# A change to a kernel

A Trainium2 kernel in raw Bass. Each change is traced through the code before it is run; then its result is given, and at the end why.

## The inputs

From the reference program:

~~~python
kernel_name = 'mk_pixart_seq_d1_seqx_r2_338e10'
~~~

The reference program's inputs, by name, type and shape:

~~~text
x: float32 [1, 4096, 512]
ctx_1024: float32 [1, 3202, 512]
cond_1024: float32 [1, 512]
L0_xcond_Wq: float32 [512, 512]
L0_xcond_bq: float32 [512]
L0_xcond_Wkv: float32 [512, 1024]
L0_xcond_bkv: float32 [1024]
L0_xcond_Wp: float32 [512, 512]
L0_xcond_bp: float32 [512]
L0_xcond_Wss_q: float32 [512, 1024]
L0_xcond_bss_q: float32 [1024]
L0_xcond_Wss_kv: float32 [512, 1024]
L0_xcond_bss_kv: float32 [1024]
~~~

## The kernel

This version passes the check below. Parts that the changes do not touch are left out, as marked.

~~~python
from contextlib import ExitStack
import concourse.bass as bass
from concourse import mybir
P = 128
F32 = mybir.dt.float32
I32 = mybir.dt.int32
ALU = mybir.AluOpType
ACT = mybir.ActivationFunctionType
AX_X = mybir.AxisListType.X
AX_XY = mybir.AxisListType.XY
RMAX = bass.bass_isa.ReduceOp.max
ds = bass.ds
# ... lines 13 to 16 left out
def cross_attention(nc, x, ctx, cond, Wq, bq, Wkv, bkv, Wp, bp, Wss_q, bss_q, Wss_kv, bss_kv, out):
    _, LQ, H = x.shape
    LKV = ctx.shape[1]
    DH = H // NH
    FT = H // P
    HG = P // DH
    NG = NH // HG
    QB = 512
    HB = QB // 2
    NB = LQ // QB
    TPB = QB // P
    NT = LKV // P
    TAIL = LKV - NT * P
    CT = 5
    NC = NT // CT
    KB = -(-LKV // QB)
    RING = 3
    PR = 5
    ADDS = NT - 1
    UNITS = NG * NB
    SCALE = float(DH) ** -0.5
    LT = P + TAIL
    assert DH == 32 and HG == 4 and NG == 4 and TAIL * HG <= 32 and NT % PR == 0 and NT % CT == 0
    assert LKV - (KB - 1) * QB == LT and KB == NB - 1 and KB % 2 == 1 and NT == 25
# ... lines 41 to 59 left out
    def rows_of(h):
        return slice(h * DH, (h + 1) * DH)
    def halves_of(half):
        return slice(half * HB, (half + 1) * HB)
    def attention():
        with ExitStack() as st:
# ... lines 66 to 72 left out
            qs = sb("qs", [P, NG, QB])
            xt = sb("xt", [P, FT, QB])
            xin = sb("xin", [P, TPB, H])
            ks = sb("ks", [P, NT * P])
# ... lines 77 to 117 left out
            pt = [part(i).rearrange("p (h q) -> p h q", h=HG) for i in range(PR)]
# ... lines 119 to 139 left out
            bank = st.enter_context(nc.psum_tensor("bank", [P, 8, 512], F32))
# ... lines 141 to 175 left out
            s_ready = sem("s_ready")
            e_done = sem("e_done")
# ... lines 178 to 180 left out
            job_taken = sem("job_taken")
# ... lines 182 to 212 left out
            def mod_cols(row, c):
                half = row[:, c // 2 * H:(c // 2 + 1) * H].rearrange("p (r t f) -> p t r f", r=HG, t=FT)
                return half[:, 2 * (c % 2):2 * (c % 2) + 2, :, :]
            def stage(b):
                return (4, 0) if b == NB - 1 else ((b - 1) % 4, (b - 1) // 4)
# ... lines 218 to 236 left out
            def q_cols(m, i):
                return slice(OUT_CUTS[i], OUT_CUTS[i + 1])
            def q_last(b, m):
                return "q", b, m, q_parts(m) - 1
            def schedule():
                jobs = []
                for b in range(NB):
                    for g in range(NG):
# ... lines 245 to 250 left out
                                jobs.extend(("y", b - 2, TPB - 1, i) for i in range(3))
                        else:
                            if b > 0:
                                jobs.extend(("y", b - 1, g - 1, i) for i in range(3))
                            if b + 1 < NB:
                                jobs.extend(("q", b + 1, g - 1, i) for i in range(q_parts(g - 1)))
                            elif g == NG - 1:
                                jobs.extend(("y", b - 1, g, i) for i in range(3))
                        jobs.extend(("o", u, half) for half in range(2))
                jobs.append(("l", UNITS - 1))
                return jobs
            JOBS = schedule()
            JOB = {job: n for n, job in enumerate(JOBS)}
            DONE = {job: n for n, job in enumerate(job for job in JOBS if job[0] != "o")}
            def o_bank(u):
                return 6 + u % 2
            def side_bank(u):
                return 7 - u % 2
            def add_of(t):
                return max(t - 1, 1) if t < 2 or t > 3 else 2
            def added(u):
                return (ADDS - 1) * u
            FOLDS = P // DH
            def items(u):
                return 2 * NT * u
            def y_cols(j, i):
                return slice(OUT_CUTS[i], OUT_CUTS[i + 1])
            def y_last(b, j):
                return "y", b, j, 2
            x_items = 2 * NT + 1
            x_kt = kt[:, 0, 0:HG * TAIL]
            x_vt = silu_w[0:TAIL * HG, :, :].rearrange("p a b -> p (a b)")
            x_qs = [qs[:, i, :] for i in range(2)]
            x_tail = [p_tail[0:TAIL * HG, :], qs[0:TAIL * HG, 2, :]]
            x_o = o_all[:, 0, :]
# ... lines 286 to 294 left out
            x_ring, x_ops, x_lps = bank[:, 0:2 * RING, :], bank[:, 6, :], bank[:, 7, :]
# ... lines 296 to 332 left out
            class Unit:
                def __init__(self, G, half, par):
                    self.G, self.par = G, par
                    self.b = 2 * half + par
                    self.u = G * NB + self.b
                    self.use = G * (NB // 2) + half
            def scores_done(U, n):
                return U.u * x_items + n + 1
            def units(eng):
                with eng.Fori(0, NG) as g:
                    with eng.Fori(0, NB // 2) as half:
                        for par in range(2):
                            yield g, Unit(g, half, par)
            def exact_blocks(eng):
                with eng.Fori(0, NB // 2) as i:
                    yield i, 0, 2 * i
                    yield i, 1, 2 * i + 1
            def exact_sync(sp):
# ... lines 351 to 353 left out
                def load_keys(g):
                    sp.wait_ge(x_o_ready, START + g * NB)
                    for c in range(NC):
                        keys = slice(c * CT * P, (c + 1) * CT * P)
                        sp.dma_start(ks[:, keys], k_dram[ds(g * P, P), keys]).then_inc(x_k_in, 16)
                        sp.dma_start(vg[:, c * CT:(c + 1) * CT, :],
                                     v_dram[keys, ds(g * P, P)].rearrange("(t p) n -> p t n", p=P)).then_inc(x_k_in, 16)
                    for h in range(HG):
                        sp.dma_start(x_kt[rows_of(h), h * TAIL:(h + 1) * TAIL],
# ... lines 363 to 372 left out
                with sp.Fori(0, NG) as g:
                    load_keys(g)
                    with sp.Fori(0, NB // 2) as half:
                        for par in range(2):
                            U = Unit(g, half, par)
# ... lines 378 to 386 left out
                for i, par, b in exact_blocks(sp):
# ... lines 388 to 390 left out
                    for j in range(HG):
                        src = r_dram[:, cols].rearrange("(g j) q -> j g q", j=HG)[j:j + 1, :, :]
                        sp.dma_start(e_r[par][rows_of(j), :, :], src.broadcast_to([DH, NG, QB])).then_inc(x_or_in[par], 16)
                    sp.wait_ge(x_y_ready, START + TPB * (b - 1))
                    sp.dma_start(e_x[par], x2[cols, :].rearrange("(j p) f -> p j f", p=P)).then_inc(x_res_in[par], 16)
            def exact_pool(pool):
                for j in range(TPB):
                    pool.wait_ge(y_out[j], 16 * (NB - 1))
# ... lines 399 to 419 left out
            def exact_tensor(pe):
                def scores(U, t, first=False):
                    if not first:
                        pe.wait_ge(x_e_done, U.u * x_items + 2 * t - 1)
                    for h in range(HG):
                        n, i = divmod(2 * t * 2 + h, 2)
                        mm = nc.tensor.matmul(x_ring[:, 2 * (n % RING) + i, :], ks[rows_of(h), t * P:(t + 1) * P],
                                              x_qs[U.par][rows_of(h), :], start=True, stop=False)
                    for h in range(HG):
                        n, i = divmod(2 * t * 2 + h, 2)
                        mm = nc.tensor.matmul(x_ring[:, 2 * (n % RING) + i, :], row1[rows_of(h), :],
                                              m_row[rows_of(h), :], start=False, stop=True)
                        if i == 1:
                            mm.then_inc(x_s_ready, 1)
                def tail_scores(U):
                    first = 2 * ((x_items - 1) % RING)
                    pe.wait_ge(x_e_done, U.u * x_items + x_items - RING)
                    nc.tensor.matmul(x_ring[0:HG * TAIL, first, :], x_kt, x_qs[U.par][:, :], start=True, stop=False)
                    nc.tensor.matmul(x_ring[0:HG * TAIL, first, :], row_tail[:, :], m_row[:, :], start=False, stop=True
                                     ).then_inc(x_s_ready, 1)
                def weigh(U, t):
# ... lines 441 to 443 left out
                    for h in range(HG):
                        mm = nc.tensor.matmul(x_ops[rows_of(h), :], vg[:, t, rows_of(h)], pt[t % PR][:, h, :],
                                              start=(t == 0), stop=False, skip_group_check=True)
                    mm.then_inc(x_pv_done, 1)
                def weigh_tail(U):
                    pe.wait_ge(x_e_done, scores_done(U, x_items - 1))
                    nc.tensor.matmul(x_ops[:, :], x_vt, x_tail[U.par], start=False, stop=True,
                                     skip_group_check=True).then_inc(x_o_ready, 1)
                def denominators(U):
                    pe.wait_ge(x_l_taken, START + U.u)
                    pe.wait_ge(x_p_added, START + ADDS * (U.u + 1))
                    for h in range(HG):
                        nc.tensor.matmul(x_lps[rows_of(h), :], ones[:, :], acc[U.par][:, h, :],
                                         start=True, stop=False, skip_group_check=True)
                    nc.tensor.matmul(x_lps[:, :], x_blk.rearrange("p h d -> p (h d)"), x_tail[U.par], start=False, stop=True,
                                     skip_group_check=True).then_inc(x_l_ready, 1)
                def row_maxima(U):
# ... lines 461 to 465 left out
                    chunks = [slice(c * 512, min((c + 1) * 512, NT * P)) for c in range((NT * P + 511) // 512)]
                    for hs in range(HG * TPB):
                        h, sub = divmod(hs, TPB)
                        rows = rows_of(h)
                        q = x_qs[U.par][rows, sub * P:(sub + 1) * P]
                        for part in range(3):
                            pe.wait_ge(x_rows_taken, START + 3 * (HG * TPB * v + hs) + part - 2)
                            if part < 2:
                                for c in range(3 * part, 3 * part + 3):
                                    mm = nc.tensor.matmul(x_ring[:, c, :], q, ks[rows, chunks[c]], start=True, stop=True)
                            else:
                                nc.tensor.matmul(x_ops[:, 0:P], q, ks[rows, chunks[6]], start=True, stop=True)
# ... lines 478 to 508 left out
            def exact_scalar(act):
                act.wait_ge(x_consts, 4 + 2 * HG)
                for g, U in units(act):
                    for t in range(NT):
                        act.wait_ge(x_pv_done, START + NT * U.u + t - PR + 1)
                        if t < PR:
                            act.wait_ge(x_p_added, START + ADDS * (U.u - 1) + add_of(t + NT - PR))
                        else:
                            act.wait_ge(x_p_added, START + ADDS * U.u + add_of(t - PR))
                        for pair in range(2):
                            n = 2 * t + pair
                            act.wait_ge(x_s_ready, scores_done(U, n))
                            first = 2 * (n % RING)
                            nc.scalar.activation(pt[t % PR][:, 2 * pair:2 * pair + 2, :], x_ring[:, first:first + 2, :],
# ... lines 523 to 525 left out
                    nc.scalar.activation(x_tail[U.par], x_ring[0:rows, 2 * ((x_items - 1) % RING), :],
# ... lines 527 to 537 left out
                for par in range(2):
                    act.wait_ge(x_y_out[par], START + 16 * NB // 2)
            def exact_vector(dve):
# ... lines 541 to 556 left out
                for g, U in units(dve):
                    row_maxima(U)
                    sums = (acc[U.par], acc2)
                    for t in [1] + list(range(3, NT)):
# ... lines 561 to 569 left out
                        nc.vector.tensor_tensor(a[:, :, :], (pt[t - 1] if k <= 2 else a)[:, :, :],
                                                pt[t % PR][:, :, :], ALU.add).then_inc(x_p_added, 1)
# ... lines 572 to 591 left out
                with dve.Fori(0, NB // 2 - 1) as i:
# ... lines 593 to 596 left out
                divide(NB // 2 - 1, 1, NB - 1)
                add_residual(NB // 2 - 1, 0, NB - 2)
                add_residual(NB // 2 - 1, 1, NB - 1)
            with nc.Block() as block:
                @block.sync
                def _(sp):
# ... lines 603 to 610 left out
                    def load_quarters(b):
# ... lines 612 to 617 left out
                        for r in range(HG):
                            src = h_dram[b * QB:(b + 1) * QB, r * P:(r + 1) * P]
                            sp.dma_start(xin[rows_of(r), :, :].rearrange("p j f -> p (j f)").rearrange("p (k f) -> p k f", f=P),
# ... lines 621 to 650 left out
                    def load_kv(u, c):
# ... lines 652 to 654 left out
                        keys = slice(c * CT * P, (c + 1) * CT * P)
                        sp.dma_start(ks[:, keys], k_dram[g * P:(g + 1) * P, keys]).then_inc(k_in[c], 16)
                        sp.dma_start(vg[:, c * CT:(c + 1) * CT, :], v_dram[keys, g * P:(g + 1) * P]
# ... lines 658 to 663 left out
                    def store_q(b, m):
                        if b == 0:
                            sp.wait_ge(kq_taken, kq_before(2) + m + 1)
                        else:
                            sp.wait_ge(job_taken, JOB[q_last(b, m)] + 1)
                        sp.dma_start(q_dram[m * P:(m + 1) * P, b * QB:(b + 1) * QB], qs[:, m, :]).then_inc(q_out[m], 16)
                    def first_folds(u):
# ... lines 671 to 675 left out
                        for h in range(HG):
                            sp.dma_start(folds[rows_of(h), :, :], both[u % 2][0:DH, :, h, :]).then_inc(fold_in, 16)
                    def store_tail(b):
                        sp.wait_ge(job_taken, JOB["p", b] + 1)
# ... lines 680 to 683 left out
                    def load_tail(u):
# ... lines 685 to 688 left out
                        for h in range(HG):
                            row = (g * HG + h) * TAIL
                            sp.dma_start(p_b[rows_of(h), :, :], pt_dram[row:row + TAIL, b * QB:(b + 1) * QB].unsqueeze(0)
# ... lines 692 to 694 left out
                    def load_xy():
                        sp.wait_ge(kq_taken, KQ_JOBS)
                        sp.wait_ge(v_out[1], 16 * (KB // 2))
                        sp.dma_start(xy[:, :, :], x2[(NB - 1) * QB:NB * QB, :].rearrange("(j p) f -> p j f", p=P)
                                     ).then_inc(xy_in, 16)
                    def store_y(j):
                        b = NB - 1
# ... lines 702 to 709 left out
                    for half in range(2):
                        sp.dma_start(wkv[:, :, half * H:(half + 1) * H],
                                     Wkv[:, half * H:(half + 1) * H].rearrange("(t p) n -> p t n", p=P)
                                     ).then_inc(wkv_in[half], 16)
# ... lines 714 to 716 left out
                    for r in range(HG):
                        sp.dma_start(wq[rows_of(r), :, :], Wq[r * P:(r + 1) * P, :].rearrange("(t p) n -> p t n", p=DH)
# ... lines 719 to 767 left out
                    for b in range(NB):
                        for g in range(NG):
# ... lines 770 to 785 left out
                            if g == 1 and b == NB - 2:
                                load_xy()
                            if g == 1 and b < NB - 1:
                                copy_x(b)
                            if g == 1 and b + 2 < NB:
# ... lines 791 to 793 left out
                            if g > 0 and b + 1 < NB:
# ... lines 795 to 797 left out
                    for j in range(TPB):
                        sp.wait_ge(y_out[j], 16 * (NB - 1))
                        sp.wait_ge(last_out[j], 16)
                        sp.wait_ge(q_out[j], 16 * NB)
# ... lines 802 to 804 left out
                def _(pool):
# ... lines 806 to 838 left out
                    def add_output(b, j):
                        if j == 0:
                            pool.wait_ge(b_added[b % 2], 16 * (b // 2 + 1))
                        pool.wait_ge(job_taken, JOB[y_last(b, j)] + 1)
                        pool.dma_start(out2[b * QB + j * P:b * QB + (j + 1) * P, :], y_sb[:, j, :],
                                       accum_op=ALU.add).then_inc(y_out[j], 16)
                    def fold(u):
                        b, g = divmod(u, NG)
                        for s in range(1, FOLDS + 1):
                            for h in range(HG):
# ... lines 849 to 852 left out
                                if s < FOLDS:
                                    pool.dma_start(folds[rows_of(h), :, :], both[u % 2][s * DH:(s + 1) * DH, :, h, :],
# ... lines 855 to 866 left out
                    for u in range(1, UNITS):
# ... lines 868 to 876 left out
                        if b == NB - 1 and g == NG - 1:
# ... lines 878 to 882 left out
                def _(pe):
                    def modulation_rows(w, n, rows):
# ... lines 885 to 888 left out
                        for k in rows:
                            if w == 1:
                                pe.wait_ge(wss_kv_in[k], 16)
                            for c in range(HG):
                                out = bank[rows_of(c), 5 + 2 * (n % 2), 0:HB]
# ... lines 894 to 897 left out
                                mm = nc.tensor.matmul(out, silu_w[:, k, :], src, start=(k == 0), stop=(k == FT - 1),
                                                      skip_group_check=True)
# ... lines 900 to 907 left out
                    def query_bias_rows():
# ... lines 909 to 911 left out
                        for k in range(FT):
                            for c in range(HG):
                                mm = nc.tensor.matmul(bank[rows_of(c), 5 + 2 * (BIAS_JOB % 2), 0:P], silu_w[:, k, :],
# ... lines 915 to 960 left out
                    def value_tail(s):
# ... lines 962 to 964 left out
                        for k in range(FT):
                            for q in range(HG):
                                mm = nc.tensor.matmul(bank[q * DH:q * DH + TAIL, 5 + 2 * (n % 2), 0:P],
                                                      ct[c % 2][:, k, P:LT], wkv[:, k, H + q * P:H + (q + 1) * P],
                                                      start=(k == 0), stop=(k == FT - 1), skip_group_check=True)
                        mm.then_inc(v_done, 1)
                    def sample():
                        pe.wait_ge(xt_ready, FT * (SAMPLE_AFTER + 2))
                        pe.wait_ge(kq_taken, kq_before(SAMPLE_AFTER) + FT)
                        for m in range(NG):
                            for h in range(HG):
                                mm = nc.tensor.matmul(bank[:, h, m * P:(m + 1) * P], k_st[0][rows_of(h), m, 0:P],
                                                      qs[rows_of(h), m, 0:P], start=True, stop=True)
# ... lines 978 to 999 left out
                    for s in range(N_SEQ):
# ... lines 1001 to 1006 left out
                                query_bias_columns()
                            if kind == "c" and (c < KB - 1 or i == 0):
                                values(s, i)
                            if kind == "c" and c == KB - 1 and i == 1:
                                value_tail(s)
                            if s == 1 and i == 1:
                                query_bias_rows()
                            if i == 1 and s + 1 < N_SEQ:
                                if s == SAMPLE_AFTER + 1:
                                    pe.wait_ge(sample_max, NG)
                                transposes(s + 1)
                        if s == 0:
                            modulation_rows(0, v_before(1) - 2, range(FT))
                        if s == SAMPLE_AFTER:
                            sample()
                    def scores(u, t):
                        g = u % NG
                        n = items(u) + 2 * t
                        if u == 0 and t == 0:
                            pe.wait_ge(xt_ready, FT * N_SEQ)
                            pe.wait_ge(kq_taken, KQ_JOBS)
                        if u == 0 and t == 1:
                            pe.wait_ge(v_taken, V_JOBS)
                        if t == 0 and u >= NG:
                            pe.wait_ge(job_taken, JOB[q_last(u // NG, g)] + 1)
                        if t % CT == 0:
                            pe.wait_ge(k_in[t // CT], 32 * (u + 1))
                        for pair in range(2):
# ... lines 1035 to 1046 stand in the diff
                        if t == 0 and u == 0:
                            pe.wait_ge(kq_taken, KQ_JOBS)
                        if t == 0 and u > 0:
                            pe.wait_ge(job_taken, JOB["o", u - 1, 0])
                        for h in range(HG):
                            mm = nc.tensor.matmul(bank[rows_of(h), o_bank(u), :], vg[:, t, rows_of(h)],
                                                  pt[t % PR][:, h, :], start=(t == 0), stop=False, skip_group_check=True)
                        mm.then_inc(pv_done, 1)
                    def free(job):
                        if JOB[job] > 0:
                            pe.wait_ge(job_taken, JOB[job])
                        else:
                            pe.wait_ge(v_taken, V_JOBS)
                    def project_queries(u, b, m, half, k):
                        job = ("q", b, m, half)
                        cols = q_cols(m, half)
                        if k == 0:
                            free(job)
                        if k == 0 and m == 0 and half == 0:
                            pe.wait_ge(turned, b)
                        for c in range(HG):
                            col = m * P + c * DH
                            mm = nc.tensor.matmul(bank[rows_of(c), side_bank(u), cols], wq[:, k, col:col + DH],
                                                  xt[:, k, cols], start=(k == 0), stop=(k == FT - 1),
                                                  skip_group_check=True)
                        if k == FT - 1:
                            mm.then_inc(job_done, 1)
                    def tail_scores(u, b):
# ... lines 1075 to 1077 left out
                        for g in range(NG):
                            mm = nc.tensor.matmul(bank[rows_of(g), side_bank(u), :], kt[:, g, :], qs[:, g, :],
                                                  start=True, stop=True, skip_group_check=True)
                        mm.then_inc(job_done, 1)
                    def output(u, b, j, i, k):
                        job = ("y", b, j, i)
                        cols = y_cols(j, i)
                        if k == 0:
                            free(job)
                        if j == 0 and i == 0:
                            pe.wait_ge(on_ready, NG * b + k + 1)
                        if b == 0 and j == 0:
                            pe.wait_ge(wp_in, 16)
                        for c in range(HG):
                            row = j * P + c * DH
                            mm = nc.tensor.matmul(bank[rows_of(c), side_bank(u), cols], on[b % 2][:, k, row:row + DH],
                                                  wp[:, k, cols], start=(k == 0), stop=(k == NG - 1),
                                                  skip_group_check=True)
                        if k == NG - 1:
                            mm.then_inc(job_done, 1)
                    def first_side(u, b, t):
                        if b > 0 and 1 <= t < 13:
                            project_queries(u, b, 3, (t - 1) // FT, (t - 1) % FT)
                        if t == 13:
                            tail_scores(u, b)
                        if b > 1 and 14 <= t < 22:
                            output(u, b - 2, TPB - 1, (t - 14) // NG, (t - 14) % NG)
                        if b > 1 and 22 <= t < 24:
                            for k in (2 * (t - 22), 2 * (t - 22) + 1):
                                output(u, b - 2, TPB - 1, 2, k)
                    def later_side(u, b, g, t):
                        if b > 0 and 1 <= t < 13:
                            output(u, b - 1, g - 1, (t - 1) // NG, (t - 1) % NG)
                        if b == NB - 1 and g == NG - 1 and 13 <= t < 24:
                            output(u, b - 1, g, (t - 13) // NG, (t - 13) % NG)
                        if b == NB - 1 and g == NG - 1 and t == 23:
                            output(u, b - 1, g, 2, NG - 1)
                        if b + 1 < NB and 13 <= t < 24:
                            project_queries(u, b + 1, g - 1, (t - 13) // FT, (t - 13) % FT)
                        if b + 1 < NB and t == 23:
                            project_queries(u, b + 1, g - 1, 2, FT - 1)
                    pe.wait_ge(fills, 1)
                    scores(0, 0)
                    for u in range(UNITS):
                        b, g = divmod(u, NG)
                        for t in range(NT):
                            if t + 1 < NT:
                                scores(u, t + 1)
                            elif u + 1 < UNITS:
                                scores(u + 1, 0)
                            weigh(u, t)
                            if g == 0:
                                first_side(u, b, t)
                            else:
                                later_side(u, b, g, t)
                    last = NB - 1
                    def last_output(j, groups):
                        for k in groups:
                            mm = nc.tensor.matmul(bank[:, j, :], on[last % 2][:, k, j * P:(j + 1) * P], wp[:, k, :],
                                                  start=(k == 0), stop=(k == NG - 1), skip_group_check=True)
# ... lines 1138 to 1146 left out
                    for h in range(HG):
                        nc.tensor.matmul(bank[rows_of(h), side_bank(UNITS), :], ones[:, :], acc[(UNITS - 1) % 2][:, h, :],
                                         start=True, stop=False, skip_group_check=True)
                    for h in range(HG):
                        mm = nc.tensor.matmul(bank[rows_of(h), side_bank(UNITS), :], ones_blk[:, h, :], p_tail[:, :],
                                              start=False, stop=True, skip_group_check=True)
# ... lines 1153 to 1156 left out
                    pe.wait_ge(job_taken, JOB["l", UNITS - 1] + 1)
# ... lines 1158 to 1160 left out
                    pe.wait_ge(on_ready, NG * NB)
# ... lines 1162 to 1166 left out
                def _(act):
                    act.wait_ge(cond_in, 16)
                    nc.scalar.activation(silu_e[:, :], cond_c[:, :], ACT.Exp, scale=-1.0).then_inc(silu_step, 1)
                    for w, bias in ((1, bss_kv), (0, bss_q)):
                        for c in range(HG):
                            row = bias.rearrange("(a n) -> a n", a=1)
                            if w == 1:
                                act.dma_start(bss_b[rows_of(c), w, :], row[:, c * HB:(c + 1) * HB].broadcast_to([DH, HB])
                                              ).then_inc(bss_in[w], 16)
                            else:
                                for t in range(2):
                                    act.dma_start(bss_b[rows_of(c), w, t * P:(t + 1) * P].rearrange("p (r f) -> p r f", r=HG),
# ... lines 1179 to 1206 left out
                    def take_keys_or_queries(s, m):
# ... lines 1208 to 1217 left out
                        dst = qs[:, m, :] if kind == "x" else k_st[c % 2][:, m, 0:width]
# ... lines 1219 to 1222 left out
                    for s in range(N_SEQ):
# ... lines 1224 to 1229 left out
                        if s == 5:
# ... lines 1231 to 1233 left out
                            for g in range(NG):
                                rows = slice(g * DH, g * DH + HG * TAIL)
# ... lines 1236 to 1238 left out
                    for h in range(HG):
                        nc.scalar.activation(kt[rows_of(h), :, h * TAIL:(h + 1) * TAIL],
                                             k_st[(KB - 1) % 2][rows_of(h), :, P:LT], ACT.Copy).then_inc(kt_ready, 1)
                    act.wait_ge(shift_ready, 1 + NG)
                    def weights(u, t):
                        b, g = divmod(u, NG)
                        act.wait_ge(s_ready, items(u) + 2 * t + 1)
                        if NT * u + t - PR >= 0:
                            act.wait_ge(pv_done, NT * u + t - PR + 1)
                            if t < PR:
                                act.wait_ge(p_added, added(u - 1) + add_of(t + NT - PR))
                            else:
                                act.wait_ge(p_added, added(u) + add_of(t - PR))
                        if u == 0 and 2 <= t < PR:
                            act.wait_ge(xs_out[t - 2], 32 if t < PR - 1 else 16)
                        for pair in range(2):
                            n = items(u) + 2 * t + pair
                            first = 2 * (n % RING)
                            if pair == 1:
                                act.wait_ge(s_ready, n + 1)
                            nc.scalar.activation(pt[t % PR][:, 2 * pair:2 * pair + 2, :], bank[:, first:first + 2, :],
                                                 ACT.Exp, scale=SCALE, bias=shift[:, g:g + 1]).then_inc(e_done, 1)
                    def finished(job):
                        act.wait_ge(job_done, DONE[job] + 1)
                    def take_queries(u, b, m, half):
                        finished(("q", b, m, half))
                        act.wait_ge(q_out[m], 16 * b)
                        nc.scalar.activation(qs[:, m, q_cols(m, half)], bank[:, side_bank(u), q_cols(m, half)],
                                             ACT.Identity, bias=bq_c[:, m:m + 1]).then_inc(job_taken, 1)
                    def take_denominators(u, of):
                        finished(("l", of))
                        nc.scalar.activation(l_sb[:, :], bank[:, side_bank(u), :], ACT.Copy).then_inc(job_taken, 1)
                    def take_tail(u, b):
                        finished(("p", b))
                        if b > 0:
                            act.wait_ge(pt_out, 16 * NG * b)
                        nc.scalar.activation(p_tail[:, :], bank[:, side_bank(u), :], ACT.Exp, scale=SCALE,
                                             bias=shift_t[:, :]).then_inc(job_taken, 1)
                    def take_output(u, b, j, i):
                        finished(("y", b, j, i))
                        if b > 0:
                            act.wait_ge(y_out[j], 16 * b)
                        nc.scalar.activation(y_sb[:, j, y_cols(j, i)], bank[:, side_bank(u), y_cols(j, i)], ACT.Copy
                                             ).then_inc(job_taken, 1)
                    def take_sums(u, half):
                        b, g = divmod(u, NG)
                        act.wait_ge(pv_done, NT * (u + 1))
                        if b > 0:
                            act.wait_ge(on_ready, NG * b)
                        nc.scalar.activation(o_all[:, g, halves_of(half)], bank[:, o_bank(u), halves_of(half)], ACT.Copy
                                             ).then_inc(job_taken, 1)
                    for u in range(UNITS):
                        b, g = divmod(u, NG)
                        for t in range(NT):
                            weights(u, t)
                            if t < 2 and u > 0:
                                take_sums(u - 1, t)
                            if g == 0:
                                if b > 0 and t in (5, 9, 13):
                                    take_queries(u, b, 3, (t - 5) // FT)
                                if t == 14:
                                    take_tail(u, b)
                                if b > 1 and t in (18, 22, 24):
                                    take_output(u, b - 2, TPB - 1, (18, 22, 24).index(t))
                            else:
                                if b > 0 and t in (5, 9, 13):
                                    take_output(u, b - 1, g - 1, (t - 5) // NG)
                                if b == NB - 1 and g == NG - 1 and t in (17, 21, 24):
                                    take_output(u, b - 1, g, (17, 21, 24).index(t))
                                if b + 1 < NB and t in (17, 21, 24):
                                    take_queries(u, b + 1, g - 1, (17, 21, 24).index(t))
                    for half in range(2):
                        take_sums(UNITS - 1, half)
                    take_denominators(UNITS, UNITS - 1)
                    with again(act):
                        exact_scalar(act)
                @block.vector
                def _(dve):
                    nc.vector.memset(ones[:, :], 1.0).then_inc(fills, 1)
                    dve.wait_ge(silu_step, 1)
                    nc.vector.tensor_scalar_add(silu_d[:, :], silu_e[:, :], 1.0).then_inc(silu_step, 1)
                    dve.wait_ge(silu_step, 2)
                    nc.vector.reciprocal(silu_r[:, :], silu_d[:, :]).then_inc(silu_step, 1)
                    dve.wait_ge(silu_step, 3)
                    nc.vector.tensor_tensor(silu_w[:, :, :], silu_r[:, :].unsqueeze(2).broadcast_to([P, FT, DH]),
                                            cond_c[:, :].unsqueeze(2).broadcast_to([P, FT, DH]),
                                            ALU.mult).then_inc(silu_step, 1)
                    def statistics(src, tiles, n):
# ... lines 1327 to 1392 left out
                    def take_values(s):
# ... lines 1394 to 1403 left out
                        if c == KB - 1:
                            n = v_before(s) + 1
                            dve.wait_ge(v_done, n + 1)
                            for q in range(HG):
                                rows, cols = slice(q * DH, q * DH + TAIL), slice(q * P, (q + 1) * P)
# ... lines 1409 to 1447 left out
                    def add_tail(u, k):
                        g = u % NG
                        if k == 0:
                            dve.wait_ge(pb_in, 16 * HG * (u + 1))
                            dve.wait_ge(vt_in, 16 * TAIL)
                            dve.wait_ge(job_taken, JOB["o", u, 1] + 1)
                            src, dst = o_all[:, g, :], o_mid[:, :]
                        else:
                            dve.wait_ge(tail_added, TAIL * u + 1)
                            src, dst = o_mid[:, :], o_all[:, g, :]
                        nc.vector.scalar_tensor_tensor(dst, p_b[:, k, :], vt[:, g, k:k + 1], src, ALU.mult, ALU.add
                                                       ).then_inc(tail_added, 1)
# ... lines 1460 to 1462 left out
                    def invert(v):
                        some = slice(v * QB // DH, (v + 1) * QB // DH)
# ... lines 1465 to 1468 left out
                    def spread(v):
                        some = slice(v * QB // DH, (v + 1) * QB // DH)
# ... lines 1471 to 1484 left out
                    def range_so_far():
                        some = slice(0, (UNITS - 1) * QB // DH)
# ... lines 1487 to 1500 left out
                    def vector_side(u, t):
# ... lines 1502 to 1511 left out
                        if g == 0 and b + 1 < NB and t == 14:
                            turn_queries(b + 1)
                        if b == NB - 2 and g == 2 and t == 14:
                            add_bias()
                        if u == UNITS - 1 and t == 22:
                            range_so_far()
                    for u in range(UNITS):
                        b, g = divmod(u, NG)
                        sums = (acc[u % 2], odd[u % 2])
                        for t in [1] + list(range(3, NT)):
                            k = add_of(t)
                            dve.wait_ge(e_done, items(u) + 2 * t + 2)
                            if k == 1 and u >= 2:
                                for h in range(HG):
                                    dve.wait_ge(folded[h], 16 * FOLDS * (u - 1))
                            if k > 2:
                                dve.wait_ge(p_added, added(u) + k - 2)
                            if k == 1 and u == 0:
                                dve.wait_ge(xs_out[3], 16)
                            a = sums[(k - 1) % 2]
                            nc.vector.tensor_tensor(a[:, :, :], (pt[t - 1] if k <= 2 else a)[:, :, :], pt[t % PR][:, :, :],
                                                    ALU.add).then_inc(p_added, 1)
                            if u > 0 and t in (3, 4):
                                add_tail(u - 1, t - 3)
                            vector_side(u, t)
                    dve.wait_ge(p_added, added(UNITS))
                    nc.vector.tensor_tensor(sums[0][:, :, :], sums[0][:, :, :], sums[1][:, :, :], ALU.add
                                            ).then_inc(p_added, 1)
                    l_turned = blocks(folds[:, 0, :])
                    r_few = r_keep[:, (UNITS - 1) * QB // DH:]
                    for k in range(TAIL):
                        add_tail(UNITS - 1, k)
                    dve.wait_ge(job_taken, JOB["l", UNITS - 1] + 1)
                    nc.vector.transpose(l_turned, blocks(l_sb[:, :])).then_inc(last_step, 1)
                    dve.wait_ge(last_step, 3)
                    nc.vector.reciprocal(r_few, l_turned[:, :, 0]).then_inc(last_step, 1)
                    dve.wait_ge(last_step, 4)
                    nc.vector.reduce_max(l_tops[:, 0, 1:2], l_turned[:, :, 0], AX_X).then_inc(last_step, 1)
                    nc.vector.reduce_max(l_tops[:, 1, 1:2], r_few, AX_X).then_inc(last_step, 1)
                    dve.wait_ge(last_step, 6)
                    nc.vector.tensor_reduce(l_top[:, :], l_tops[:, :, :], op=ALU.max, axis=AX_X).then_inc(range_step, 1)
# ... lines 1553 to 1562 left out
                    nc.vector.tensor_tensor(on[(NB - 1) % 2][:, NG - 1, :], o_all[:, NG - 1, :], r_sb[:, :], ALU.mult
# ... lines 1564 to 1568 left out
                    for j in range(TPB):
                        dve.wait_ge(y_out[j], 16 * (NB - 1))
# ... lines 1571 to 1594 left out
~~~

## The check

Each version is built for the chip and then run in the instruction-level simulator with its race detector on. The run must end, and the outputs must be finite and agree with the reference within bounds. A version can fail by a data race, a semaphore race, a deadlock, NaN or inf, wrong values, a read of memory that it has not written, or a refusal by the build. The simulator fills memory that was never written with NaN and refuses most reads of bytes that still belong to an earlier tile.

## Change 1, to the kernel above

~~~diff
--- before.py
+++ after.py
@@ -1035,12 +1035,9 @@
                             i = n + pair
                             if i >= RING:
                                 pe.wait_ge(e_done, i - RING + 1)
-                            for side in range(2):
-                                out = slice(side * P // 2, (side + 1) * P // 2)
-                                keys = slice(t * P + side * P // 2, t * P + (side + 1) * P // 2)
-                                for h in (2 * pair, 2 * pair + 1):
-                                    mm = nc.tensor.matmul(bank[out, 2 * (i % RING) + h % 2, :], ks[rows_of(h), keys],
-                                                          qs[rows_of(h), g, :], start=True, stop=True)
+                            for h in (2 * pair, 2 * pair + 1):
+                                mm = nc.tensor.matmul(bank[:, 2 * (i % RING) + h % 2, :], ks[rows_of(h), t * P:(t + 1) * P],
+                                                      qs[rows_of(h), g, :], start=True, stop=True)
                             mm.then_inc(s_ready, 1)
                     def weigh(u, t):
                         pe.wait_ge(e_done, items(u) + 2 * t + 2)
~~~

### Trace

1. There is one hunk, in `scores(u, t)` of the main pass. The `for side in range(2)` loop goes, with the locals `out` and `keys`. Each of the two heads of a pair now issues one matmul into `bank[:, 2 * (i % RING) + h % 2, :]` from `ks[rows_of(h), t * P:(t + 1) * P]` and `qs[rows_of(h), g, :]`. Before, it issued two of 64 output partitions each. Touched: PSUM banks 0 to 5, `ks`, `qs`, semaphore `s_ready`. No wait is edited.

2. Coverage. The old sides wrote partitions 0 to 63 from keys t*128 to t*128+63, and 64 to 127 from the next 64 keys. The new slice maps key t*128+p to partition p for all 128. For t=0 the keys are 0 to 127; for t=12, 1536 to 1663; for t=24, 3072 to 3199, and `ks` has NT*P = 3200 columns. Every old element is written with the same 32-term contraction, so values and bounds are unchanged.

3. Is the operand shape legal? The stationary operand is 32 partitions by 128 columns, the moving one 32 by 512, and the output 128 partitions by 512 fp32, which is one 2 KiB bank. Row starts are 0, 32, 64 and 96. The output starts at partition 0, so the column tile is 0. The Trainium skill's TensorE page allows 32-row strips at 0/32/64/96, at most 128 stationary columns and 512 moving ones. The exact pass also issues `x_ring[:, 2 * (n % RING) + i, :], ks[rows_of(h), t * P:(t + 1) * P], x_qs[U.par][rows_of(h), :]`, the same shapes on the same tensors, and `x_qs` is `qs[:, i, :]`. The form builds there.

4. Do two row tiles meet in one bank? For u=0, t=0, pair 0, i=0: h=0 writes bank 0 and h=1 writes bank 1. Pair 1, i=1: h=2 writes bank 2, h=3 bank 3. At t=1, i=2: h=0 in bank 4, h=1 in bank 5. Then i=3: h=2 in bank 0, h=3 in bank 1. Bank 0 is thus reused by a different row tile, after `pe.wait_ge(e_done, i - RING + 1)`, here e_done >= 1. That count comes from the activation that read banks 0 and 1, which itself waited for `s_ready` 1. The earlier write is complete by then.

5. The same wait orders the scalar read before the overwrite. A middle item, u=7, t=12, pair 1: `items(7)` = 350, i = 375, 375 % 3 = 0, banks 0 and 1, and the wait is e_done >= 373. The activation of item 372 is the 373rd increment and read those banks. The last item, u=UNITS-1, t=24, pair 1, has i = 50*UNITS-1 and waits for i-2, the same distance. No bank collision with ScalarE arises.

6. Does the increment still cover both heads? `mm.then_inc(s_ready, 1)` now sits on the h=2*pair+1 matmul, whose predecessor is the h=2*pair one. The TensorE page states that matmuls start and complete in program order, including across row tiles, so the last one's increment covers both. `weights` waits `items(u) + 2 * t + 1` for pair 0 and `n + 1` for pair 1. There is still one increment per pair, 50 per unit, so all counts hold and no deadlock is introduced.

7. Accumulation bits. Each matmul has start=True and stop=True and is its own group. Its zero region is now all four quadrants of its bank, where the two halves formerly covered two quadrants each. Does another open group live there? Output sums are in bank 6 + u % 2 and side jobs in 7 - u % 2, both outside banks 0 to 5. Nothing is cleared that belongs to another group.

8. Early users of banks 0 to 5 include `sample()`, which writes banks 0 to 3, and setup jobs, which use 5 + 2*(n % 2). Before the first scores stand `pe.wait_ge(xt_ready, FT * N_SEQ)` and `kq_taken, KQ_JOBS`; at u=0, t=1, whose first item uses banks 4 and 5, there is `v_taken, V_JOBS`. These lines are untouched, and the union of written bytes per item is identical.

9. Operand readiness. `k_in[t // CT]` at 32*(u+1) precedes each chunk of five tiles, and the 128-key slice stays inside one chunk: t=4 ends at 640 = CT*P. The `q_last` wait still guards `qs` for u >= NG. Readers finish no later than `s_ready` as before, so the reload guards keep their meaning, though the body of `load_kv` is partly left out.

10. Removed names: `out`, `keys` and `side` have no later use in `scores`; `mm` is assigned in the head loop before its increment.

11. Weighing: no wait went away, the bytes and values are the same, and the shape is already used. The riskiest access is the full 128-partition write by different row tiles into recycled ring banks, closed by `pe.wait_ge(e_done, i - RING + 1)` with the `h % 2` bank split. The forecast is a pass.

Verdict before the run: it passes the check (chance of passing: 96 in 100).

### Result

The version passed the check.

## Why change 1 passed

A near version failed with a data race:

~~~text
PsumBankConflict: PSUM bank conflict (core 0): Activation READ(bank) and the earlier PE WRITE(bank) both use PSUM bank 0, partitions 0-31, and nothing orders them: the earlier instruction is PE instruction #475 and engine Activation is only synchronized with PE instructions through #474.
Prior Instruction I-3464 :  PE Matmult out=[dt.float32@bank_set+256:[[4096, 64], [1, 256]]] in=[dt.float32@qs_set+256:[[2048, 32], [1, 256]], dt.float32@ks_set:[[3200, 32], [1, 64]]] start_tensor_calc=True stop_tensor_calc=True tile_size=(32, 64) tile_position=(0, 0) 
[cut]
~~~

From that version to this one (the hunks that bear on the fault; 5 others are left out):

~~~diff
--- before.py
+++ after.py
@@ -266,5 +266,5 @@
                 return 6 + u % 2
             def side_bank(u):
-                return 4 + u % 2
+                return 7 - u % 2
             def add_of(t):
                 return max(t - 1, 1) if t < 2 or t > 3 else 2
@@ -1031,15 +1032,11 @@
                         if t % CT == 0:
                             pe.wait_ge(k_in[t // CT], 32 * (u + 1))
-                        for half in range(2):
-                            n = items(u) + 2 * t + half
-                            if n >= 2:
-                                pe.wait_ge(e_done, n - 1)
-                            for side in range(2):
-                                out = slice(side * P // 2, (side + 1) * P // 2)
-                                keys = slice(t * P + side * P // 2, t * P + (side + 1) * P // 2)
-                                for h in range(HG):
-                                    mm = nc.tensor.matmul(bank[out, h, halves_of(half)], ks[rows_of(h), keys],
-                                                          qs[rows_of(h), g, halves_of(half)], start=True, stop=True,
-                                                          skip_group_check=True)
+                        for pair in range(2):
+                            i = n + pair
+                            if i >= RING:
+                                pe.wait_ge(e_done, i - RING + 1)
+                            for h in (2 * pair, 2 * pair + 1):
+                                mm = nc.tensor.matmul(bank[:, 2 * (i % RING) + h % 2, :], ks[rows_of(h), t * P:(t + 1) * P],
+                                                      qs[rows_of(h), g, :], start=True, stop=True)
                             mm.then_inc(s_ready, 1)
                     def weigh(u, t):
@@ -1252,7 +1251,8 @@
                         for pair in range(2):
                             n = items(u) + 2 * t + pair
+                            first = 2 * (n % RING)
                             if pair == 1:
                                 act.wait_ge(s_ready, n + 1)
-                            nc.scalar.activation(pt[t % PR][:, :, halves_of(pair)], bank[:, 0:HG, halves_of(pair)],
+                            nc.scalar.activation(pt[t % PR][:, 2 * pair:2 * pair + 2, :], bank[:, first:first + 2, :],
                                                  ACT.Exp, scale=SCALE, bias=shift[:, g:g + 1]).then_inc(e_done, 1)
                     def finished(job):
~~~

The easiest place to break was a score write into a bank that ScalarE is still reading. Here item `i` writes only banks `2 * (i % RING)` and the next one. `weights` reads exactly those through `first = 2 * (n % RING)`, and `pe.wait_ge(e_done, i - RING + 1)` holds PE until the read three items back has ended. The change alters only how many matmuls fill each bank; the same 128 partitions are written from the same keys, and the last head's matmul still carries `s_ready`.

The near version split each item by columns. Both halves used banks 0 to 3, and `if n >= 2: pe.wait_ge(e_done, n - 1)` let half 1 start before the half 0 read had ended. The message's write at `bank_set+256`, `qs_set+256`, `ks_set` with `tile_size=(32, 64)` is head 0, side 0, half 1 of a `t` = 0, `g` = 0 item. It is PE #475, one past the #474 that Activation had waited for. The columns are disjoint, but the bank is shared. The PSUM page forbids that per bank and 32-partition quadrant, and the message reports it. Moving `side_bank` from `4 + u % 2` to `7 - u % 2` freed banks 4 and 5 for the ring.

On a chip. No chip run of this version is shown, and a pass in the simulator leaves that open.

The trace in hindsight. The forecast was right. Steps 4 and 5 decided it: reused banks are held by the `e_done` wait. Recounted: `items(7)` = 350, `i` = 375, banks 0 and 1, wait 373, which is item 372's increment. The pass settles, for the simulator, the doubts on operand form and on the single `s_ready` increment covering both heads. Step 9 rested partly on the left-out body of `load_kv`, and step 8 on setup code not fully printed.

To carry over. When score matmuls into a PSUM ring are regrouped, check for each item that its whole banks, not just its columns, differ from those ScalarE may still be reading, and that the wait distance is at most the ring depth.
